# A change to a kernel

A Trainium2 kernel in Tile. Each change is traced through the code before it is run; then its result is given, and at the end why.

## The reference

~~~python
import numpy as np
import jax
import jax.numpy as jnp
def _softmax(x, axis=-1):
    return jax.nn.softmax(x, axis=axis)
def _gelu(x):
    return jax.nn.gelu(x, approximate=True)
def _silu(x):
    return jax.nn.silu(x)
def _sigmoid(x):
    return jax.nn.sigmoid(x)
def _layernorm(x, axis=-1, eps=1e-05):
    m = jnp.mean(x, axis=axis, keepdims=True)
    v = jnp.var(x, axis=axis, keepdims=True)
    return (x - m) / jnp.sqrt(v + eps)
def _scatter_add(tgt, idx, src, axis=0):
    return tgt.at[idx].add(src)
def _segment_sum(src, seg, n):
    return jax.ops.segment_sum(src, seg, n)
kernel_name = 'mk_macaron_d1_jaxref_r8_032874'
def setup_inputs(seed: int=0):
    np.random.seed(seed)
    _w = jnp.asarray
    def _L0_attn_setup():
        import jax, jax.numpy as jnp
        import numpy as np
        BATCH, SEQ, D_MODEL, N_HEADS, D_HEAD = (2, 256, 256, 16, 128)
        ATTN_SCALE = np.sqrt(D_HEAD).astype(np.float32)
        IGNORE = jnp.float32(-100000.0)
        key = jax.random.key(seed)
        ks = jax.random.split(key, 5)
        init = 1.0 / np.sqrt(D_MODEL)
        return {'x': jax.random.normal(ks[0], (BATCH, SEQ, D_MODEL), jnp.float32), 'W_Q': jax.random.normal(ks[1], (N_HEADS, D_MODEL, D_HEAD), jnp.float32) * init, 'W_K': jax.random.normal(ks[2], (N_HEADS, D_MODEL, D_HEAD), jnp.float32) * init, 'W_V': jax.random.normal(ks[3], (N_HEADS, D_MODEL, D_HEAD), jnp.float32) * init, 'W_O': jax.random.normal(ks[4], (N_HEADS, D_HEAD, D_MODEL), jnp.float32) * init, 'b_Q': jnp.zeros((N_HEADS, D_HEAD), jnp.float32), 'b_K': jnp.zeros((N_HEADS, D_HEAD), jnp.float32), 'b_V': jnp.zeros((N_HEADS, D_HEAD), jnp.float32), 'b_O': jnp.zeros((D_MODEL,), jnp.float32)}
    _L0_attn_in = _L0_attn_setup()
    def _L0_ffn_setup():
        import jax, jax.numpy as jnp
        import numpy as np
        H = 256
        E = 8
        TOP_K = 2
        I_MOE = 176
        I_SH = 704
        BS, NT = (2, 64)
        key = jax.random.key(seed)
        ks = jax.random.split(key, 7)
        s = lambda d: (1.0 / np.sqrt(d)).astype(np.float32)
        return {'hidden_states': jax.random.normal(ks[0], (BS, NT, H), jnp.float32), 'gate_w': jax.random.normal(ks[1], (E, H), jnp.float32) * s(H), 'w1': jax.random.normal(ks[2], (E, 2 * I_MOE, H), jnp.float32) * s(H), 'w2': jax.random.normal(ks[3], (E, H, I_MOE), jnp.float32) * s(I_MOE), 'shared_gate_up_w': jax.random.normal(ks[4], (2 * I_SH, H), jnp.float32) * s(H), 'shared_down_w': jax.random.normal(ks[5], (H, I_SH), jnp.float32) * s(I_SH), 'shared_gate_w': jax.random.normal(ks[6], (1, H), jnp.float32) * s(H)}
    _L0_ffn_in = _L0_ffn_setup()
    _d = {'L0_attn_x': _L0_attn_in['x'], 'L0_attn_W_Q': _L0_attn_in['W_Q'], 'L0_attn_W_K': _L0_attn_in['W_K'], 'L0_attn_W_V': _L0_attn_in['W_V'], 'L0_attn_W_O': _L0_attn_in['W_O'], 'L0_attn_b_Q': _L0_attn_in['b_Q'], 'L0_attn_b_K': _L0_attn_in['b_K'], 'L0_attn_b_V': _L0_attn_in['b_V'], 'L0_attn_b_O': _L0_attn_in['b_O'], 'L0_ffn_gate_w': _L0_ffn_in['gate_w'], 'L0_ffn_w1': _L0_ffn_in['w1'], 'L0_ffn_w2': _L0_ffn_in['w2'], 'L0_ffn_shared_gate_up_w': _L0_ffn_in['shared_gate_up_w'], 'L0_ffn_shared_down_w': _L0_ffn_in['shared_down_w'], 'L0_ffn_shared_gate_w': _L0_ffn_in['shared_gate_w']}
    _x0 = _d['L0_attn_x']
    _d['L0_attn_x'] = jax.random.normal(jax.random.fold_in(jax.random.key(seed), 1), (4, 256, 256), dtype=_x0.dtype)
    del _x0
    return _d
def reference(L0_attn_x, L0_attn_W_Q, L0_attn_W_K, L0_attn_W_V, L0_attn_W_O, L0_attn_b_Q, L0_attn_b_K, L0_attn_b_V, L0_attn_b_O, L0_ffn_gate_w, L0_ffn_w1, L0_ffn_w2, L0_ffn_shared_gate_up_w, L0_ffn_shared_down_w, L0_ffn_shared_gate_w):
    def _L0_attn_ref(x, W_Q, W_K, W_V, W_O, b_Q, b_K, b_V, b_O):
        import jax, jax.numpy as jnp
        import numpy as np
        BATCH, SEQ, D_MODEL, N_HEADS, D_HEAD = (2, 256, 256, 16, 128)
        ATTN_SCALE = np.sqrt(D_HEAD).astype(np.float32)
        IGNORE = jnp.float32(-100000.0)
        q = jnp.einsum('bpd,hde->bphe', x, W_Q) + b_Q
        k = jnp.einsum('bpd,hde->bphe', x, W_K) + b_K
        v = jnp.einsum('bpd,hde->bphe', x, W_V) + b_V
        scores = jnp.einsum('bqhe,bkhe->bhqk', q, k) / ATTN_SCALE
        S = x.shape[1]
        causal = jnp.tril(jnp.ones((S, S), bool))
        scores = jnp.where(causal, scores, IGNORE)
        attn = jax.nn.softmax(scores, axis=-1)
        z = jnp.einsum('bkhe,bhqk->bqhe', v, attn)
        out = jnp.einsum('bqhe,hed->bqd', z, W_O) + b_O
        return out
    def _L0_ffn_ref(hidden_states, gate_w, w1, w2, shared_gate_up_w, shared_down_w, shared_gate_w):
        import jax, jax.numpy as jnp
        import numpy as np
        H = 256
        E = 8
        TOP_K = 2
        I_MOE = 176
        I_SH = 704
        BS, NT = (2, 64)
        bs, nt, h = hidden_states.shape
        x = hidden_states.reshape(-1, h)
        T = x.shape[0]
        gu = x @ shared_gate_up_w.T
        g, u = jnp.split(gu, 2, axis=-1)
        shared = jax.nn.silu(g) * u @ shared_down_w.T
        shared = jax.nn.sigmoid(x @ shared_gate_w.T) * shared
        logits = x @ gate_w.T
        probs = jax.nn.softmax(logits.astype(jnp.float32), axis=-1)
        top_w, top_i = jax.lax.top_k(probs, TOP_K)
        top_w = top_w / jnp.sum(top_w, axis=-1, keepdims=True)
        combine = jnp.zeros((T, E), top_w.dtype).at[jnp.arange(T)[:, None], top_i].set(top_w)
        gu_e = jnp.einsum('th,eih->tei', x, w1)
        ge, ue = jnp.split(gu_e, 2, axis=-1)
        he = jax.nn.silu(ge) * ue
        ye = jnp.einsum('tei,ehi->teh', he, w2)
        out = jnp.einsum('teh,te->th', ye, combine.astype(x.dtype)) + shared
        return out.reshape(bs, nt, h)
    x = L0_attn_x
    x = x + 0.5 * _L0_ffn_ref(_layernorm(x, axis=-1), L0_ffn_gate_w, L0_ffn_w1, L0_ffn_w2, L0_ffn_shared_gate_up_w, L0_ffn_shared_down_w, L0_ffn_shared_gate_w)
    x = x + _L0_attn_ref(_layernorm(x, axis=-1), L0_attn_W_Q, L0_attn_W_K, L0_attn_W_V, L0_attn_W_O, L0_attn_b_Q, L0_attn_b_K, L0_attn_b_V, L0_attn_b_O)
    x = x + 0.5 * _L0_ffn_ref(_layernorm(x, axis=-1), L0_ffn_gate_w, L0_ffn_w1, L0_ffn_w2, L0_ffn_shared_gate_up_w, L0_ffn_shared_down_w, L0_ffn_shared_gate_w)
    return x
_drawn_inputs = setup_inputs
def setup_inputs(seed=0):
    import zlib
    import numpy as np
    out = dict(_drawn_inputs(seed))
    spreads = {'L0_attn_b_Q': (0.0, 0.1),
     'L0_attn_b_K': (0.0, 0.1),
     'L0_attn_b_V': (0.0, 0.1),
     'L0_attn_b_O': (0.0, 0.1)}
    factors = {}
    for name, (base, spread) in spreads.items():
        noise = np.random.default_rng([zlib.crc32(name.encode()), seed]).standard_normal(out[name].shape)
        drawn = base * np.exp(spread * noise) if base else spread * noise
        out[name] = jnp.asarray(drawn.astype(out[name].dtype))
    for name, factor in factors.items():
        out[name] = (out[name] * factor).astype(out[name].dtype)
    return out
~~~

## The kernel

This version passes the check below.

~~~python
import math
from contextlib import ExitStack
import concourse.bass as bass
import concourse.tile as tile
from concourse import mybir
from concourse.masks import make_identity
from concourse._compat import with_exitstack
F32 = mybir.dt.float32
F32R = mybir.dt.float32r
BF16 = mybir.dt.bfloat16
I32 = mybir.dt.int32
AF = mybir.ActivationFunctionType
ALU = mybir.AluOpType
AX = mybir.AxisListType
P = 128
B, S, D = 4, 256, 256
H, DH = 16, 128
E, IM, ISH = 8, 176, 704
NT = B * S // P
TPB = 4
NB = NT // TPB
TB = TPB * P
DC = D // P
GU = 2 * IM
REST = IM - P
HALF = 64
NSC = ISH // P
GH = 2
NG = H // GH
SLOT_TILES = 2 * NT + E - 1
NEG = -1.0e30
LN_EPS = 1e-5
SCALE = 1.0 / math.sqrt(DH)
CONSTS = {
    "ident": P, "before": P, "iota": P, "mask": 3 * P, "rank": NT * E, "thr": E * NT,
    "edge": SLOT_TILES + 1, "tok": 2 * NT,
}
@with_exitstack
def tile_macaron(
    ctx: ExitStack,
    tc: tile.TileContext,
    x,
    w_route,
    w_gu,
    w_down,
    w_sgu,
    w_sdown,
    w_heads,
    b_qkv,
    b_o,
    consts,
    out,
):
    nc = tc.nc
    const = ctx.enter_context(tc.tile_pool(name="const", bufs=1))
    work = ctx.enter_context(tc.tile_pool(name="work", bufs=2))
    small = ctx.enter_context(tc.tile_pool(name="small", bufs=1))
    psum = ctx.enter_context(tc.tile_pool(name="psum", bufs=2, space=bass.MemoryType.PSUM))
    dram = ctx.enter_context(tc.tile_pool(name="dram", bufs=1, space=bass.MemoryType.DRAM))
    def ps_a(name):
        return psum.tile([P, 512], F32, tag="a", name=name, bufs=4)
    def ps_b(name):
        return psum.tile([P, 512], F32, tag="b", name=name)
    def ps_c(name):
        return psum.tile([P, 512], F32, tag="c", name=name)
    normed = dram.tile([B * S, D], F32, name="normed")
    results = dram.tile([SLOT_TILES * P, D], F32, name="results")
    def keep(name, shape, dtype=F32):
        return const.tile(list(shape), dtype, tag=name, name=name)
    def carve(area, start, shape, dtype=None):
        size = math.prod(shape)
        if dtype == BF16:
            size //= 2
        v = area[:, start : start + size]
        if dtype is not None:
            v = v.bitcast(dtype)
        if len(shape) == 2:
            v = v.rearrange("p (a b) -> p a b", b=shape[1])
        elif len(shape) == 3:
            v = v.rearrange("p (a b c) -> p a b c", b=shape[1], c=shape[2])
        return v
    W = DC * GH * DH
    m = {}
    def area(name, phase, size, dtype):
        return work.tile([P, size], dtype, tag=name, name=f"{name}_{phase}", bufs=1)
    def area_a(phase):
        t = area("area_a", phase, E * DC * GU, F32R)
        if phase != 2:
            m["w1lo"] = t.rearrange("p (e i) -> p e i", e=E)
            m["w1lo_flat"] = t
            return
        m["wqk0"] = [[carve(t, (q * 2 + i) * W, [DC, GH * DH]) for i in range(2)] for q in range(2)]
        m["wo"] = [carve(t, (4 + i) * W, [GH, D]) for i in range(2)]
        m["wv"] = [carve(t, (6 + i) * W, [DC, GH * DH]) for i in range(2)]
        m["z"] = [[carve(t, 8 * W + i * TB, [TB]) for i in range(2)]]
    def area_b(phase):
        t1 = area("area_b1", phase, 6 * TB, F32R)
        t2 = area("area_b2", phase, 5 * TB, F32 if phase == 2 else F32R)
        if phase != 2:
            m["hid"] = [carve((t1, t2)[i // 6], i % 6 * TB, [TB]) for i in range(11)]
            return
        m["wqk1"] = [[carve(t1, (q * 2 + i) * W, [DC, GH * DH]) for i in range(2)] for q in range(2)]
        m["z"].append([carve(t1, 4 * W + i * TB, [TB]) for i in range(2)])
        m["v"] = [carve(t2, 2 * b * TB, [TPB, GH * DH]) for b in range(2)]
        m["aT"] = [carve(t2, 4 * TB, [3 * P])]
    def area_c(phase):
        t1 = area("area_c1", phase, 2688, F32 if phase == 2 else F32R)
        t2 = area("area_c2", phase, 1536, F32)
        if phase == 2:
            m["q"] = [carve(t1, b * TB, [TB]) for b in range(2)]
            m["k"] = [carve(t1, (2 + b) * TB, [TB]) for b in range(2)]
            m["aT"].append(carve(t1, 4 * TB, [3 * P]))
            m["s"] = [carve(t2, b * 3 * P, [3, P]) for b in range(4)]
            return
        m["xgT"] = [[carve(t1, (b * 2 + i) * D, [DC, P]) for i in range(2)] for b in range(3)]
        m["hT"] = [carve(t1, 1536 + b * 384, [2, P]) for b in range(3)]
        m["hL"] = [carve(t1, 1536 + b * 384 + 256, [P]) for b in range(3)]
        m["xg"] = [carve(t2, b * D, [D]) for b in range(4)]
        m["y"] = [carve(t2, 1024 + b * D, [D]) for b in range(2)]
        J = SLOT_TILES
        m["past"] = carve(t2, 0, [2 * NT, J + 1])
        m["here"] = carve(t2, 2 * NT * (J + 1), [2, 2 * NT, J], BF16)
        m["at"] = carve(t2, 1024, [2, NT, E])
    xt = [keep(f"x{blk}", [P, TPB, D]) for blk in range(NB)]
    def load_x(blk, t0, t1):
        rows = slice((blk * TPB + t0) * P, (blk * TPB + t1) * P)
        nc.sync.dma_start(xt[blk][:, t0:t1, :], x[rows, :].rearrange("(t p) d -> p t d", p=P))
    cst = keep("cst", [P, sum(CONSTS.values())])
    part, at = {}, 0
    for name, size in CONSTS.items():
        part[name] = cst[:, at : at + size]
        at += size
    ident = part["ident"]
    mask = part["mask"].rearrange("p (b k) -> p b k", k=P)
    rank = part["rank"].rearrange("p (t e) -> p t e", e=E)
    thr = part["thr"].rearrange("p (e j) -> p e j", e=E)
    tok = part["tok"].rearrange("p (i t) -> p i t", i=2)
    def split(raw, hi, lo, lo_eng=None):
        nc.scalar.copy(hi, raw)
        (lo_eng or nc.vector).tensor_tensor(lo, raw, hi, ALU.subtract)
    def staged(name, shape, src, queue):
        t = work.tile(shape, F32, tag="stage", name=name, bufs=3)
        queue.dma_start(t, src)
        return t
    half = keep("half", [P, TPB])
    nc.gpsimd.memset(half, -0.5)
    wr = [keep(f"wr{i}", [P, DC, P], F32R) for i in range(2)]
    for i in range(2):
        nc.gpsimd.memset(wr[i].bitcast(F32), 0.0)
    def router_weights():
        raw = staged("wr_raw", [P, DC, E + 1], w_route, nc.sync)
        split(raw, wr[0][:, :, : E + 1], wr[1][:, :, : E + 1])
    wsgu = [keep(f"wsgu{i}", [P, 11, DC, P], F32R) for i in range(2)]
    def sgu_weights(c):
        n = slice(c, min(c + 2, 11))
        raw = staged(f"sgu{c}", [P, n.stop - n.start, DC, P], w_sgu[:, n], nc.sync)
        split(raw, wsgu[0][:, n], wsgu[1][:, n])
    wsdown = [keep(f"wsdown{i}", [P, NSC + 1, D], F32R) for i in range(2)]
    def sdown_weights(c):
        n = slice(c, c + 2)
        raw = staged(f"sdown{c}", [P, 2, D], w_sdown[:, n], nc.sync)
        split(raw, wsdown[0][:, n], wsdown[1][:, n])
    one8 = keep("one8", [P, E])
    nc.gpsimd.memset(one8, 1.0)
    ones = keep("ones", [P, P], BF16)
    nc.gpsimd.memset(ones, 1.0)
    hid = [keep(f"hid{i}", [P, 2 * P]) for i in range(2)]
    for t in hid:
        nc.gpsimd.memset(t[:, P:], 0.0)
    w1hi = keep("w1hi", [P, E, DC * GU], F32R)
    w2 = [keep(f"w2{i}", [P, E, 2, D], F32R) for i in range(2)]
    before = keep("before", [P, P], BF16)
    def gu_weights(n, e, lo_eng):
        raw = staged(f"w1_{n}_{e}", [P, DC * GU], w_gu[:, e, :], nc.sync)
        if n == 1:
            nc.scalar.copy(w1hi[:, e], raw)
        lo_eng.tensor_tensor(m["w1lo"][:, e], raw, w1hi[:, e], ALU.subtract)
    def down_weights(e, lo_eng):
        raw = staged(f"w2_{e}", [P, 2, D], w_down[e], nc.sync)
        split(raw, w2[0][:, e], w2[1][:, e], lo_eng)
    def passes(ps, ws, xs, start, stop):
        for i, (a, b) in enumerate(((0, 0), (0, 1), (1, 0))):
            nc.tensor.matmul(ps, ws[a], xs[b], start=start and i == 0, stop=stop and i == 2)
    xT = [[keep(f"xT{blk}{i}", [P, DC, TB], F32R) for i in range(2)] for blk in range(NB)]
    xn = {}
    mvs, rss = {}, {}
    def stats(blk, n, tt):
        nm = f"{n}_{blk}"
        if tt == 0:
            mvs[blk] = small.tile([P, TPB, 2], F32, tag="mv", name=f"mv_{nm}", bufs=2)
        st = small.tile([P, 6], F32, tag="st", name=f"st_{nm}_{tt}", bufs=4)
        nc.vector.bn_stats(st, xt[blk][:, tt, :])
        return lambda: nc.vector.bn_aggr(mvs[blk][:, tt, :], st)
    def root(blk, n):
        rss[blk] = rs = small.tile([P, TPB], F32, tag="rs", name=f"rs_{n}_{blk}", bufs=2)
        nc.vector.tensor_scalar(rs, mvs[blk][:, :, 1], LN_EPS, None, ALU.add)
        nc.gpsimd.tensor_tensor(rs, rs, half, ALU.pow)
    def measure(blk, n):
        for f in [stats(blk, n, tt) for tt in range(TPB)]:
            f()
        root(blk, n)
    def norm(blk, n):
        xn[n, blk] = t = work.tile([P, TPB, D], F32, tag="xn", name=f"xn_{n}_{blk}", bufs=1)
        for tt in range(TPB):
            nc.vector.tensor_scalar(
                t[:, tt, :], xt[blk][:, tt, :], mvs[blk][:, tt, 0:1], rss[blk][:, tt : tt + 1],
                ALU.subtract, ALU.mult,
            )
        if n != 2:
            nc.sync.dma_start(
                normed[blk * TB : (blk + 1) * TB, :].rearrange("(t p) d -> p t d", p=P), t
            )
    def turn(blk, n):
        pts = [ps_b(f"lnp_{n}_{blk}_{dc}") for dc in range(DC)]
        for dc in range(DC):
            for tt in range(TPB):
                nc.tensor.transpose(
                    pts[dc][:, tt * P : (tt + 1) * P], xn[n, blk][:, tt, dc * P : (dc + 1) * P], ident
                )
            nc.scalar.copy(xT[blk][0][:, dc, :], pts[dc])
            nc.vector.tensor_tensor(xT[blk][1][:, dc, :], pts[dc], xT[blk][0][:, dc, :], ALU.subtract)
    lg = {}
    lT = {}
    def stat(n, name, shape=(P, NT), dt=F32):
        return small.tile(list(shape), dt, tag=name, name=f"{name}_{n}")
    def logits(blk, n):
        pl = ps_b(f"pl_{n}_{blk}")
        for dc in range(DC):
            passes(pl, [w[:, dc, :] for w in wr], [t[:, dc, :] for t in xT[blk]], dc == 0, dc == DC - 1)
        lT[blk] = work.tile([P, TB], F32, tag="h", name=f"lT_{n}_{blk}")
        nc.vector.tensor_copy(lT[blk][: E + 1, :], pl[: E + 1, :])
    def logits_turn(blk, n):
        if blk == 0:
            lg[n] = stat(n, "lg", (P, NT, E + 1))
        pt = ps_b(f"plt_{n}_{blk}")
        for tt in range(TPB):
            nc.tensor.transpose(
                pt[:, tt * 16 : tt * 16 + E + 1], lT[blk][: E + 1, tt * P : (tt + 1) * P],
                ident[: E + 1, : E + 1],
            )
        nc.vector.tensor_copy(
            lg[n][:, blk * TPB : (blk + 1) * TPB, :],
            pt[:, : TPB * 16].rearrange("p (t e) -> p t e", e=16)[:, :, : E + 1],
        )
    def route(n):
        lo = lg[n][:, :, :E]
        oh = stat(n, "oh", (P, 2, NT, E))
        gates = stat(n, "gates", (P, 3, NT))
        def spread(t):
            return t.unsqueeze(2).to_broadcast([P, NT, E])
        def first_max(src, k, oh_k):
            m = stat(n, f"m{k}")
            nc.vector.tensor_reduce(m, src, AX.X, ALU.max)
            eq = stat(n, "eq", (P, NT, E))
            nc.vector.tensor_tensor(eq, src, spread(m), ALU.is_equal)
            nc.vector.tensor_mul(eq, eq, rank)
            r = stat(n, "r")
            nc.vector.tensor_reduce(r, eq, AX.X, ALU.max)
            nc.vector.tensor_tensor(oh_k, eq, spread(r), ALU.is_equal)
            return m
        m1 = first_max(lo, 1, oh[:, 0])
        rest = stat(n, "rest", (P, NT, E))
        nc.vector.scalar_tensor_tensor(rest, oh[:, 0], -3.0e38, lo, ALU.mult, ALU.add)
        m2 = first_max(rest, 2, oh[:, 1])
        both = stat(n, "both", (P, NT + 1, E), BF16)
        nc.vector.memset(both[:, NT, :], 0.0)
        nc.vector.tensor_tensor(both[:, :NT, :], oh[:, 0], oh[:, 1], ALU.add)
        nc.vector.tensor_sub(gates[:, 0, :], m1, m2)
        nc.vector.tensor_sub(gates[:, 1, :], m2, m1)
        nc.vector.tensor_copy(gates[:, 2, :], lg[n][:, :, E])
        nc.scalar.activation(gates, gates, AF.Tanh, scale=0.5)
        nc.vector.tensor_scalar(gates, gates, 0.25, 0.25, ALU.mult, ALU.add)
        yield gates, None, None
        pr = ps_b(f"pr_{n}")
        nc.tensor.matmul(
            pr[:, : (NT + 1) * E], before, both.rearrange("p t e -> p (t e)"), start=True, stop=False
        )
        for t in range(NT):
            nc.tensor.matmul(
                pr[:, (t + 1) * E : (NT + 1) * E].rearrange("p (t e) -> p t e", e=E),
                ones,
                both[:, t : t + 1, :].to_broadcast([P, NT - t, E]),
                start=False,
                stop=t == NT - 1,
            )
        rk = stat(n, "rk", (P, NT + 1, E))
        nc.vector.tensor_copy(rk, pr[:, : (NT + 1) * E].rearrange("p (t e) -> p t e", e=E))
        more = stat(n, "more", (P, E, NT))
        nc.vector.tensor_tensor(
            more, rk[:, NT, :].unsqueeze(2).to_broadcast([P, E, NT]), thr, ALU.is_gt
        )
        nt_e = stat(n, "nt_e", (P, E))
        nc.vector.tensor_reduce(nt_e, more, AX.X, ALU.add)
        end = stat(n, "end", (P, E))
        nc.vector.tensor_tensor_scan(end, one8, nt_e, 0.0, ALU.mult, ALU.add)
        first = stat(n, "first", (P, E))
        nc.vector.tensor_sub(first, end, nt_e)
        nc.vector.scalar_tensor_tensor(
            rk[:, :NT, :], first.unsqueeze(1).to_broadcast([P, NT, E]), float(P), rk[:, :NT, :],
            ALU.mult, ALU.add,
        )
        atk = m["at"]
        nc.vector.tensor_tensor(
            atk, oh, rk[:, :NT, :].unsqueeze(1).to_broadcast([P, 2, NT, E]), ALU.mult
        )
        slot = stat(n, "slot", (P, 2 * NT))
        nc.vector.tensor_reduce(slot, atk.rearrange("p k t e -> p (k t) e"), AX.X, ALU.add)
        J = SLOT_TILES
        past = m["past"]
        nc.vector.tensor_tensor(
            past,
            slot.unsqueeze(2).to_broadcast([P, 2 * NT, J + 1]),
            part["edge"].unsqueeze(1).to_broadcast([P, 2 * NT, J + 1]),
            ALU.is_ge,
        )
        tiles = stat(n, "tiles", (P, 2 * NT))
        nc.vector.tensor_reduce(tiles, past, AX.X, ALU.add)
        place = stat(n, "place", (P, 2 * NT))
        nc.vector.scalar_tensor_tensor(place, tiles, -float(P), slot, ALU.mult, ALU.add)
        nc.vector.tensor_scalar(place, place, float(P), None, ALU.add)
        yield gates, None, None
        nc.vector.tensor_tensor(past[:, :, :J], past[:, :, :J], past[:, :, 1:], ALU.subtract)
        here = m["here"]
        for i in range(2):
            for k in range(2):
                ts = slice(k * NT, (k + 1) * NT)
                nc.vector.tensor_tensor(
                    here[:, i, ts, :], past[:, ts, :J],
                    tok[:, i, :].unsqueeze(2).to_broadcast([P, NT, J]), ALU.mult,
                )
        lanes = work.tile([P, 2 * NT, P], BF16, tag="xn", name=f"lanes_{n}", bufs=1)
        for k in range(2):
            ts = slice(k * NT, (k + 1) * NT)
            nc.vector.tensor_tensor(
                lanes[:, ts, :],
                place[:, ts].unsqueeze(2).to_broadcast([P, NT, P]),
                part["iota"].unsqueeze(1).to_broadcast([P, NT, P]),
                ALU.is_equal,
            )
        yield gates, None, None
        pi = ps_b(f"pi_{n}")
        for t in range(2 * NT):
            nc.tensor.matmul(
                pi[:, : 2 * J].rearrange("p (i j) -> p i j", i=2),
                lanes[:, t, :], here[:, :, t, :], start=t == 0, stop=t == 2 * NT - 1,
            )
        token = stat(n, "token", (P, J), I32)
        with nc.allow_low_precision("whole numbers below 1024"):
            nc.vector.tensor_reduce(
                token, pi[:, : 2 * J].rearrange("p (i j) -> p j i", i=2), AX.X, ALU.add
            )
        done = stat(n, "done", (1, J, E))
        nc.vector.tensor_scalar(end[0:1], end[0:1], float(P), None, ALU.mult)
        nc.vector.tensor_tensor(
            done, end[0:1].unsqueeze(1).to_broadcast([1, J, E]),
            part["edge"][0:1, :J].unsqueeze(2).to_broadcast([1, J, E]), ALU.is_le,
        )
        ex = stat(n, "ex", (1, J))
        nc.vector.tensor_reduce(ex, done, AX.X, ALU.add)
        expert = stat(n, "expert", (1, J), I32)
        nc.vector.tensor_scalar(expert, ex, float(E - 1), None, ALU.min)
        slot_i = stat(n, "slot_i", (P, 2 * NT), I32)
        nc.vector.tensor_copy(slot_i, slot)
        yield gates, (expert, token), slot_i
    def fetch(j, token):
        nc.gpsimd.indirect_dma_start(
            out=m["xg"][j % 4],
            out_offset=None,
            in_=normed[:, :],
            in_offset=bass.IndirectOffsetOnAxis(ap=token[:, j : j + 1], axis=0),
            bounds_check=B * S - 1,
            oob_is_err=True,
        )
    def expert_a(n, j):
        pt = ps_b(f"pxg_{n}_{j}")
        for dc in range(DC):
            nc.tensor.transpose(
                pt[:, dc * P : (dc + 1) * P], m["xg"][j % 4][:, dc * P : (dc + 1) * P], ident
            )
        pt3 = pt[:, :D].rearrange("p (c t) -> p c t", c=DC)
        t = m["xgT"][j % 3]
        nc.scalar.copy(t[0], pt3)
        nc.vector.tensor_tensor(t[1], pt3, t[0], ALU.subtract)
    w1f = w1hi.rearrange("p e i -> p (e i)")
    w2f = [w.rearrange("p e c d -> p (e c d)") for w in w2]
    chosen = {}
    def expert_b(n, j, expert):
        chosen[j] = e = nc.tensor.value_load(expert[0:1, j : j + 1], min_val=0, max_val=E - 1)
        pg = ps_a(f"pg_{n}_{j}")
        for dc in range(DC):
            cols = bass.ds(e * (DC * GU) + dc * GU, GU)
            passes(
                pg[:, :GU], [t[:, dc, :] for t in m["xgT"][j % 3]], [w1f[:, cols], m["w1lo_flat"][:, cols]],
                dc == 0, dc == DC - 1,
            )
        sl = work.tile([P, IM], F32, tag="sl", name=f"sl_{n}_{j}")
        nc.scalar.activation(sl, pg[:, :IM], AF.Silu)
        h = hid[j % 2]
        nc.vector.tensor_mul(h[:, :P], sl[:, :P], pg[:, IM : IM + P])
        nc.vector.tensor_mul(
            h[:, P:].rearrange("p (i r) -> p i r", i=2)[:, :, :REST],
            sl[:, P:].unsqueeze(1).to_broadcast([P, 2, REST]),
            pg[:, IM + P : GU].unsqueeze(1).to_broadcast([P, 2, REST]),
        )
    def expert_c(n, j):
        ph = ps_c(f"ph_{n}_{j}")
        for c in range(2):
            nc.tensor.transpose(
                ph[:, c * P : (c + 1) * P], hid[j % 2][:, c * P : (c + 1) * P], ident
            )
        t = m["hT"][j % 3]
        nc.scalar.copy(t.rearrange("p c t -> p (c t)"), ph[:, : 2 * P])
        nc.vector.tensor_tensor(m["hL"][j % 3], ph[:, :P], t[:, 0, :], ALU.subtract)
        nc.vector.tensor_tensor(t[HALF:, 1, :], ph[HALF:, P : 2 * P], t[HALF:, 1, :], ALU.subtract)
    def expert_d(n, j):
        e = chosen[j]
        py = ps_a(f"py_{n}_{j}")
        at = [bass.ds(e * (2 * D) + c * D, D) for c in range(2)]
        t = m["hT"][j % 3]
        passes(py[:, :D], (t[:, 0, :], m["hL"][j % 3]), [w[:, at[0]] for w in w2f], True, False)
        for i in range(2):
            nc.tensor.matmul(py[:, :D], t[:, 1, :], w2f[i][:, at[1]], start=False, stop=i == 1)
        nc.scalar.copy(m["y"][j % 2], py[:, :D])
        nc.sync.dma_start(results[j * P : (j + 1) * P, :], m["y"][j % 2])
    back = {}
    def fetch_back(t, n, slot):
        for k in range(2):
            if t < 2:
                g = m["xg"][2 * t + k]
            else:
                g = work.tile([P, D], F32, tag="back", name=f"back_{n}_{t}_{k}", bufs=4)
            back[t, k] = g
            nc.gpsimd.indirect_dma_start(
                out=g,
                out_offset=None,
                in_=results[:, :],
                in_offset=bass.IndirectOffsetOnAxis(
                    ap=slot[:, k * NT + t : k * NT + t + 1], axis=0
                ),
                bounds_check=SLOT_TILES * P - 1,
                oob_is_err=True,
            )
    def combine(t, gates):
        xx = xt[t // TPB][:, t % TPB, :]
        for k in range(2):
            nc.vector.scalar_tensor_tensor(
                xx, back[t, k], gates[:, k, t : t + 1], xx, ALU.mult, ALU.add
            )
    def shared_up(blk, n):
        xs = xT[blk]
        for i, c in enumerate((NSC, *range(NSC))):
            nm = f"{n}_{blk}_{c}"
            last = c == NSC
            ps = []
            for k in range(1 if last else 2):
                p = ps_a(f"psh_{nm}_{k}")
                for dc in range(DC):
                    passes(
                        p, [w[:, 2 * c + k, dc, :] for w in wsgu], [t[:, dc, :] for t in xs],
                        dc == 0, dc == DC - 1,
                    )
                ps.append(p)
                if k == 0 and not last:
                    yield
            h = work.tile([P, TB], F32, tag="h", name=f"h_{nm}")
            hi = m["hid"][0 if last else 2 * c + 1]
            if last:
                up = slice(HALF, P)
                nc.scalar.activation(h[up], ps[0][:HALF], AF.Silu)
                nc.vector.tensor_mul(h[up], h[up], ps[0][up])
                nc.vector.tensor_copy(hi[up], h[up])
                nc.scalar.copy(hi[:HALF], hi[up])
                nc.vector.tensor_tensor(hi[up], h[up], hi[up], ALU.subtract)
            else:
                nc.scalar.activation(h, ps[0], AF.Silu)
                nc.vector.tensor_mul(h, h, ps[1])
                split(h, hi, m["hid"][2 * c + 2])
            yield
    def shared_down(blk, n, tt, gates):
        cols = slice(tt * P, (tt + 1) * P)
        po = ps_c(f"pso_{n}_{blk}_{tt}")
        for i in range(2):
            nc.tensor.matmul(
                po[:, :D], m["hid"][0][:, cols], wsdown[i][:, NSC, :], start=i == 0, stop=False
            )
        for c in range(NSC):
            passes(
                po[:, :D], [t[:, cols] for t in m["hid"][2 * c + 1 : 2 * c + 3]],
                [w[:, c, :] for w in wsdown], False, c == NSC - 1,
            )
        xx = xt[blk][:, tt, :]
        t = blk * TPB + tt
        nc.vector.scalar_tensor_tensor(xx, po[:, :D], gates[:, 2, t : t + 1], xx, ALU.mult, ALU.add)
    bqkv = keep("bqkv", [P, 3, H])
    bq, bk, bv = (bqkv[:, i, :] for i in range(3))
    bo = keep("bo", [P, D])
    def biases():
        nc.sync.dma_start(bqkv, b_qkv)
        nc.sync.dma_start(bo, b_o.partition_broadcast(P))
    raws = {}
    def load_head(g, name):
        raws[name] = staged(f"w{name}_raw{g}", [P, 2, GH * DH], w_heads[g, "qkvo".index(name)], nc.sync)
    def split_head(g, name):
        w = {"q": m[f"wqk{g % 2}"][0], "k": m[f"wqk{g % 2}"][1], "v": m["wv"], "o": m["wo"]}[name]
        split(raws[name], w[0], w[1], nc.gpsimd)
    units = [(g, blk, j) for g in range(NG) for blk in range(NB) for j in range(GH)]
    def project(i, name):
        g, blk, j = units[i]
        h = g * GH + j
        w = m[f"wqk{g % 2}"]["qk".index(name)]
        pp = ps_a(f"p{name}_{blk}_{h}")
        for dc in range(DC):
            passes(
                pp, [t[:, dc, j * DH : (j + 1) * DH] for t in w], [t[:, dc, :] for t in xT[blk]],
                dc == 0, dc == DC - 1,
            )
        if name == "q":
            nc.scalar.activation(m["q"][i % 2], pp, AF.Identity, bias=bq[:, h : h + 1])
        else:
            nc.vector.tensor_scalar(m["k"][i % 2], pp, bk[:, h : h + 1], None, ALU.add)
    def values(i, b):
        g, blk, _ = units[i]
        pv = ps_a(f"pv_{blk}_{g}_{b}")
        for k in range(2):
            cols = slice((2 * b + k) * P, (2 * b + k + 1) * P)
            for dc in range(DC):
                passes(
                    pv[:, k * GH * DH : (k + 1) * GH * DH], [t[:, dc, cols] for t in xT[blk]],
                    [w[:, dc, :] for w in m["wv"]], dc == 0, dc == DC - 1,
                )
        nc.scalar.copy(
            m["v"][i // GH % 2][:, 2 * b : 2 * b + 2, :], pv.rearrange("p (t e) -> p t e", t=2)
        )
    sums = {}
    def scores(i, b):
        o = b * S
        nm = f"{i}_{b}"
        q, k = m["q"][i % 2], m["k"][i % 2]
        ps = ps_b(f"ps_{nm}")
        nc.tensor.matmul(ps[:, 0:P], q[:, o : o + P], k[:, o : o + P], start=True, stop=True)
        nc.tensor.matmul(ps[:, P : 3 * P], q[:, o + P : o + S], k[:, o : o + S], start=True, stop=True)
        s = m["s"][(2 * i + b) % 4]
        flat = s.rearrange("p b k -> p (b k)")
        mflat = mask.rearrange("p b k -> p (b k)")
        mx = small.tile([P, 2], F32, tag="mx", name=f"mx_{nm}", bufs=4)
        parts = (slice(0, P), slice(P, 3 * P))
        for r, cols in enumerate(parts):
            nc.vector.tensor_tensor_reduce(
                out=flat[:, cols], in0=ps[:, cols], in1=mflat[:, cols], scale=1.0, scalar=NEG,
                op0=ALU.add, op1=ALU.max, accum_out=mx[:, r : r + 1],
            )
        nc.vector.tensor_scalar(mx, mx, -SCALE, None, ALU.mult)
        sums[b] = sm = small.tile([P, 2], F32, tag="sums", name=f"sums_{nm}", bufs=4)
        for r, cols in enumerate(parts):
            nc.scalar.activation(
                flat[:, cols], flat[:, cols], AF.Exp, bias=mx[:, r : r + 1], scale=SCALE,
                accum_out=sm[:, r : r + 1],
            )
    def soften(i, b):
        flat = m["s"][(2 * i + b) % 4].rearrange("p b k -> p (b k)")
        nc.vector.reciprocal(sums[b], sums[b])
        for r, cols in enumerate((slice(0, P), slice(P, 3 * P))):
            nc.vector.tensor_scalar(flat[:, cols], flat[:, cols], sums[b][:, r : r + 1], None, ALU.mult)
    def turn_scores(i, b):
        pt = ps_c(f"pt_{i}_{b}")
        for r in range(3):
            nc.tensor.transpose(pt[:, r * P : (r + 1) * P], m["s"][(2 * i + b) % 4][:, r, :], ident)
        a = m["aT"][b]
        if b == 0:
            nc.scalar.copy(a, pt[:, : 3 * P])
        else:
            nc.vector.tensor_copy(a, pt[:, : 3 * P])
    def weigh(i):
        g, blk, j = units[i]
        h = g * GH + j
        pz = ps_a(f"pz_{i}")
        v = m["v"][i // GH % 2]
        for b in range(2):
            o = b * S
            a = m["aT"][b]
            vs = [v[:, 2 * b + k, j * DH : (j + 1) * DH] for k in range(2)]
            nc.tensor.matmul(pz[:, o : o + S], vs[0], a[:, : 2 * P], start=True, stop=False)
            nc.tensor.matmul(pz[:, o + P : o + S], vs[1], a[:, 2 * P :], start=False, stop=True)
        zi = m["z"][j]
        nc.scalar.activation(zi[0], pz, AF.Identity, bias=bv[:, h : h + 1])
        nc.vector.scalar_tensor_tensor(zi[1], pz, bv[:, h : h + 1], zi[0], ALU.add, ALU.subtract)
    def project_out(i, b):
        g, blk, _ = units[i]
        po = ps_a(f"po_{blk}_{g}_{b}")
        for k in range(2):
            cols = slice((2 * b + k) * P, (2 * b + k + 1) * P)
            for j in range(GH):
                passes(
                    po[:, k * D : (k + 1) * D], [t[:, cols] for t in m["z"][j]],
                    [w[:, j, :] for w in m["wo"]], j == 0, j == GH - 1,
                )
        xx = xt[blk][:, 2 * b : 2 * b + 2, :].rearrange("p t d -> p (t d)")
        nc.vector.tensor_add(xx, po, xx)
    def attention_step(i, extra=()):
        extra = dict(extra)
        def do(k):
            for f in extra.get(k, ()):
                f()
        j = units[i][2]
        nxt = i + 1 if i + 1 < len(units) else None
        scores(i, 0)
        scores(i, 1)
        do(0)
        if nxt:
            project(nxt, "q")
        soften(i, 0)
        do(1)
        if nxt:
            project(nxt, "k")
        soften(i, 1)
        do(2)
        def others(b):
            if j == 0 and i > 0:
                project_out(i - 2, b)
            elif j == 1 and nxt:
                values(nxt, b)
        others(0)
        turn_scores(i, 0)
        turn_scores(i, 1)
        do(3)
        others(1)
        do(4)
        weigh(i)
        do(5)
    def add_bo(blk):
        nc.vector.tensor_add(xt[blk], xt[blk], bo.unsqueeze(1).to_broadcast([P, TPB, D]))
    def up_then_down(blk, n, state):
        yield from shared_up(blk, n)
        for tt in range(TPB):
            shared_down(blk, n, tt, state["gates"])
            yield
    def weave(main, steps, plan):
        for i in range(steps):
            if next(main, main) is main:
                break
            for f in plan.get(i, ()):
                f()
    def ffn(n, ahead, plan, tail_plan):
        state = {}
        def routing():
            if "steps" not in state:
                state["steps"] = route(n)
            state["gates"], tiles, state["slot"] = next(state["steps"])
            if tiles:
                state["expert"], state["token"] = tiles
        def first_fetches():
            for j in range(4):
                fetch(j, state["token"])
        act = {
            "measure": lambda blk: measure(blk, n),
            "norm": lambda blk: norm(blk, n),
            "turn": lambda blk: turn(blk, n),
            "logits": lambda blk: logits(blk, n),
            "lturn": lambda blk: logits_turn(blk, n),
            "route": lambda _: routing(),
            "fetch": lambda _: first_fetches(),
            "a": lambda j: expert_a(n, j),
        }
        def planned(plan):
            return {
                k: [f if callable(f) else (lambda f=f: act[f[0]](f[1])) for f in fs]
                for k, fs in plan.items()
            }
        count = 11 + TPB
        weave(up_then_down(0, n, state), count, planned(plan))
        rest = up_then_down(1, n, state)
        weave(rest, ahead, {k - count: v for k, v in planned(plan).items()})
        J = SLOT_TILES
        for j in range(J + 2):
            if j + 4 < J:
                fetch(j + 4, state["token"])
            if j < J:
                expert_b(n, j, state["expert"])
            if 1 <= j <= J:
                expert_c(n, j - 1)
            if j + 2 < J:
                expert_a(n, j + 2)
            if j >= 2:
                expert_d(n, j - 2)
        weave(rest, count, tail_plan(state))
    def also(plan, more):
        for k, fs in more:
            plan.setdefault(k, []).extend(fs)
        return plan
    def heads(g, *names):
        return [lambda n=n: load_head(g, n) for n in names]
    def splits(g, *names):
        return [lambda n=n: split_head(g, n) for n in names]
    for area_x in (area_a, area_b, area_c):
        area_x(1)
    load_x(0, 0, 2)
    load_x(0, 2, 4)
    measure(0, 1)
    nc.sync.dma_start(cst[:, :P], consts[:, :P])
    sgu_weights(10)
    router_weights()
    norm(0, 1)
    sgu_weights(0)
    load_x(1, 0, 4)
    nc.sync.dma_start(cst[:, P:], consts[:, P:])
    turn(0, 1)
    def tail1(state):
        gates, slot = state["gates"], state["slot"]
        def come(t):
            combine(t, gates)
            stats(t // TPB, 2, t % TPB)()
        state1.update(state, come=come)
        area_a(2)
        for t in range(TPB):
            fetch_back(t, 1, slot)
        return {
            0: heads(0, "q", "k", "v"),
            1: splits(0, "q"),
            2: splits(0, "k"),
            3: [lambda: come(0), *splits(0, "v"), *heads(0, "o")],
            5: [lambda: come(1)],
            6: splits(0, "o"),
            7: [lambda: come(2)],
            8: [lambda: come(3), lambda: root(0, 2)],
            9: [lambda: [fetch_back(TPB + t, 1, slot) for t in range(TPB)], lambda: norm(0, 2)],
            10: [lambda: turn(0, 2)],
        }
    state1 = {}
    plan = {
        0: [("measure", 1)],
        1: [lambda: sgu_weights(2), ("norm", 1)],
        2: [("turn", 1), ("logits", 0)],
        3: [lambda: sgu_weights(4), ("lturn", 0)],
        4: [("logits", 1)],
        5: [lambda: sgu_weights(6), ("lturn", 1)],
        6: [("route", 0), lambda: nc.vector.tensor_copy(before, part["before"])],
        7: [lambda: sgu_weights(8)],
        8: [("route", 0), lambda: sdown_weights(4)],
        9: [("route", 0), lambda: sdown_weights(0)],
        10: [lambda: sdown_weights(2)],
        12: [("route", 0), ("fetch", 0), biases],
        16: [("a", 0)],
        17: [("a", 1)],
    }
    also(plan, [(3 + e, [lambda e=e: gu_weights(1, e, nc.gpsimd)]) for e in range(E)])
    also(plan, [(8 + e, [lambda e=e: down_weights(e, nc.vector)]) for e in range(E)])
    ffn(1, 3, plan, tail1)
    area_b(2)
    area_c(2)
    project(0, "q")
    project(0, "k")
    values(0, 0)
    for tt in range(TPB):
        state1["come"](TPB + tt)
    root(1, 2)
    values(0, 1)
    last = len(units) - 1
    for i in range(last + 1):
        g, r = divmod(i, 4)
        extra = {}
        if i == 0:
            extra = {1: [lambda: norm(1, 2)], 3: [lambda: turn(1, 2)], 5: [lambda: add_bo(0)]}
        if i == 1:
            extra = {5: [lambda: add_bo(1)]}
        if g + 1 < NG:
            also(extra, {
                0: [(2, heads(g + 1, "q", "k")), (5, splits(g + 1, "q"))],
                1: [(2, splits(g + 1, "k")), (5, heads(g + 1, "v"))],
                2: [(2, splits(g + 1, "v"))],
                3: [],
            }[r])
        if g > 0 and r == 0:
            also(extra, [(4, heads(g, "o"))])
        if g > 0 and r == 1:
            also(extra, [(1, splits(g, "o"))])
        if i == last:
            extra = {
                2: [lambda: measure(0, 3)], 4: [lambda: norm(0, 3)], 5: [lambda: turn(0, 3)]
            }
        attention_step(i, extra)
    for b in range(2):
        project_out(last - 1, b)
    for area_x in (area_a, area_b, area_c):
        area_x(3)
    def tail3(state):
        gates, slot = state["gates"], state["slot"]
        def finish(t):
            combine(t, gates)
            if t < TPB:
                write(t)
        for t in range(NT):
            fetch_back(t, 3, slot)
        return {
            3: [lambda: finish(0)],
            5: [lambda: finish(1)],
            7: [lambda: finish(2)],
            8: [lambda: finish(3)],
            9: [lambda: finish(4)],
            10: [lambda: write(4), lambda: finish(5)],
            11: [lambda: write(5), lambda: finish(6)],
            12: [lambda: write(6), lambda: finish(7)],
            13: [lambda: write(7)],
        }
    def write(t):
        nc.sync.dma_start(out[t * P : (t + 1) * P, :], xt[t // TPB][:, t % TPB, :])
    plan = {
        0: [("measure", 1)],
        1: [("logits", 0)],
        2: [("norm", 1)],
        3: [("lturn", 0)],
        4: [("turn", 1)],
        5: [("logits", 1)],
        6: [("lturn", 1)],
        7: [("route", 0)],
        9: [("route", 0)],
        10: [("route", 0)],
        13: [("route", 0), ("fetch", 0)],
        15: [("a", 0), ("a", 1)],
    }
    also(plan, [(e, [lambda e=e: gu_weights(3, e, nc.gpsimd)]) for e in range(E)])
    ffn(3, 1, plan, tail3)
def kernel(**inputs):
    import numpy as np
    import concourse.bacc as bacc
    from concourse.bass_utils import run_bass_kernel_spmd
    a = {n.removeprefix("L0_"): np.asarray(v) for n, v in inputs.items()}
    w1 = a["ffn_w1"].transpose(2, 0, 1)
    w1 = w1.reshape(DC, P, E, GU).transpose(1, 2, 0, 3)
    sgu = a["ffn_shared_gate_up_w"]
    g, u = sgu[:ISH], sgu[ISH:]
    n = NSC * P
    chunks = np.stack([g[:n].reshape(NSC, P, D), u[:n].reshape(NSC, P, D)], axis=1)
    sgu = np.concatenate([chunks.reshape(2 * n, D), g[n:], u[n:]], axis=0)
    sgu = sgu.reshape(2 * NSC + 1, P, DC, P).transpose(3, 0, 2, 1)
    route = np.concatenate([a["ffn_gate_w"], a["ffn_shared_gate_w"]], axis=0)
    w2 = a["ffn_w2"].transpose(0, 2, 1)
    rest = np.pad(w2[:, P:], ((0, 0), (0, HALF - REST), (0, 0)))
    down = np.stack([w2[:, :P], np.concatenate([rest, rest], axis=1)], axis=2)
    sdown = a["ffn_shared_down_w"].T
    sdown = np.concatenate([sdown, sdown[n:]], axis=0).reshape(NSC + 1, P, D).transpose(1, 0, 2)
    heads = [
        a[f"attn_W_{n}"].reshape(NG, GH, DC, P, DH).transpose(0, 3, 2, 1, 4).reshape(NG, P, DC, GH * DH)
        for n in "QKV"
    ]
    heads.append(a["attn_W_O"].reshape(NG, GH, DH, D).transpose(0, 2, 1, 3))
    heads = np.stack(heads, axis=1)
    arrays = {
        "x": a["attn_x"].reshape(B * S, D),
        "w_route": route.T.reshape(DC, P, E + 1).transpose(1, 0, 2),
        "w_gu": w1.reshape(P, E, DC * GU),
        "w_down": down,
        "w_sgu": sgu,
        "w_sdown": sdown,
        "w_heads": heads,
        "b_qkv": np.stack([a[f"attn_b_{n}"].T for n in "QKV"], axis=1),
        "b_o": a["attn_b_O"],
    }
    row = np.arange(P)
    consts = {
        "ident": np.eye(P),
        "before": row[:, None] < row[None, :],
        "iota": np.tile(row, (P, 1)),
        "mask": np.concatenate([NEG * (row[:, None] < row[None, :] - o) for o in (0, P, 0)], axis=1),
        "rank": np.tile(E - np.arange(E), (P, NT)),
        "thr": np.tile(P * np.arange(NT), (P, E)),
        "edge": np.tile(P * np.arange(SLOT_TILES + 1), (P, 1)),
        "tok": np.concatenate([row[:, None].repeat(NT, axis=1), np.tile(P * np.arange(NT), (P, 1))], axis=1),
    }
    arrays["consts"] = np.concatenate([consts[n] for n in CONSTS], axis=1).astype(np.float32)
    arrays = {f"in_{n}": np.ascontiguousarray(v) for n, v in arrays.items()}
    nc = bacc.Bacc("TRN2", target_bir_lowering=False, num_devices=1)
    args = [
        nc.dram_tensor(n, v.shape, mybir.dt.from_np(v.dtype), kind="ExternalInput").ap()
        for n, v in arrays.items()
    ]
    out = nc.dram_tensor("out", (B * S, D), F32, kind="ExternalOutput").ap()
    with tile.TileContext(nc) as tc:
        tile_macaron(tc, *args, out)
    r = run_bass_kernel_spmd(nc, [arrays], core_ids=[0])
    return r.results[0]["out"].reshape(B, S, D)
~~~

## The check

Each version is built for the chip and then run in the instruction-level simulator with its race detector on. The run must end, and the outputs must be finite and agree with the reference within bounds. A version can fail by a data race, a semaphore race, a deadlock, NaN or inf, wrong values, a read of memory that it has not written, or a refusal by the build. The simulator fills memory that was never written with NaN and refuses most reads of bytes that still belong to an earlier tile. Tile gives a tile its slot at its first write; tiles of one tag take their slots in the order in which the code first writes them, while other ready work may be reordered; a deadlock over slots is found when the kernel is built. The race detector takes semaphore waits and drains, with what follows from them, as order. Queue order serves between TensorE's matmuls and transposes, except in the row-tile case below; on another engine it does not order a compute instruction's write after an earlier compute instruction's read, whatever the distance. It also counts as data races, when nothing orders them, two engines on one PSUM bank and 32-partition quadrant, reads included; two matmuls from different row tiles of one tiling mode into one bank and quadrant; and two Pool instructions in which different Q7 cores both read or both write the same 16 partitions, the cores being counted from each operand's start partition. A wait on an engine's compute instruction covers its earlier compute instructions. Most reads of SBUF or PSUM bytes last written under another tensor's name are refused, padding included.

## Change 1, to the kernel above

~~~diff
--- before.py
+++ after.py
@@ -385,7 +385,15 @@
     w2f = [w.rearrange("p e c d -> p (e c d)") for w in w2]
     chosen = {}
     def expert_b(n, j, expert):
-        chosen[j] = e = nc.tensor.value_load(expert[0:1, j : j + 1], min_val=0, max_val=E - 1)
+        if j % 4 == 0:
+            n4 = min(4, SLOT_TILES - j)
+            _, vals = nc.values_load_multi_w_load_instructions(
+                expert[0:1, j : j + n4], engines=[mybir.EngineType.PE], min_val=0, max_val=E - 1,
+                skip_runtime_bounds_check_because="a count of ones, cut at E - 1",
+            )
+            for k in range(n4):
+                chosen[j + k] = vals[k]
+        e = chosen[j]
         pg = ps_a(f"pg_{n}_{j}")
         for dc in range(DC):
             cols = bass.ds(e * (DC * GU) + dc * GU, GU)
@@ -755,6 +763,8 @@
     root(1, 2)
     values(0, 1)
     last = len(units) - 1
+    attn_order = tc.manual_schedule(engines={mybir.EngineType.PE, mybir.EngineType.DVE, mybir.EngineType.Activation})
+    attn_order.__enter__()
     for i in range(last + 1):
         g, r = divmod(i, 4)
         extra = {}
@@ -778,6 +788,7 @@
                 2: [lambda: measure(0, 3)], 4: [lambda: norm(0, 3)], 5: [lambda: turn(0, 3)]
             }
         attention_step(i, extra)
+    attn_order.__exit__(None, None, None)
     for b in range(2):
         project_out(last - 1, b)
     for area_x in (area_a, area_b, area_c):
@@ -793,13 +804,12 @@
         return {
             3: [lambda: finish(0)],
             5: [lambda: finish(1)],
-            7: [lambda: finish(2)],
-            8: [lambda: finish(3)],
-            9: [lambda: finish(4)],
-            10: [lambda: write(4), lambda: finish(5)],
-            11: [lambda: write(5), lambda: finish(6)],
-            12: [lambda: write(6), lambda: finish(7)],
-            13: [lambda: write(7)],
+            6: [lambda: finish(2)],
+            7: [lambda: finish(3)],
+            8: [lambda: finish(4), lambda: write(4)],
+            9: [lambda: finish(5), lambda: write(5)],
+            10: [lambda: finish(6), lambda: write(6)],
+            11: [lambda: finish(7), lambda: write(7)],
         }
     def write(t):
         nc.sync.dma_start(out[t * P : (t + 1) * P, :], xt[t // TPB][:, t % TPB, :])
@@ -817,8 +827,8 @@
         13: [("route", 0), ("fetch", 0)],
         15: [("a", 0), ("a", 1)],
     }
-    also(plan, [(e, [lambda e=e: gu_weights(3, e, nc.gpsimd)]) for e in range(E)])
-    ffn(3, 1, plan, tail3)
+    also(plan, [(3 + e, [lambda e=e: gu_weights(3, e, nc.gpsimd)]) for e in range(E)])
+    ffn(3, 3, plan, tail3)
 def kernel(**inputs):
     import numpy as np
     import concourse.bacc as bacc
~~~

### Trace

1. The diff, hunk by hunk.
   - Hunk 1: `expert_b` replaces a per-tile `value_load` by a group load at `j % 4 == 0` into `chosen[j..j+n4-1]`, reading `expert[0:1, j:j+n4]` on PE.
   - Hunks 2 and 3: `tc.manual_schedule` for PE, DVE and Activation encloses the attention loop. It touches the order of those queues, PSUM tags a, b, c, and tags `xn`, `mv`, `rs`, `st`, `stage`, `mx`, `sums`, `area_b1`, `area_c2`.
   - Hunk 4: `tail3` moves `finish` and `write` to steps 3, 5 to 11. It touches `xt`, `xg`, the `back` tag and `out`.
   - Hunk 5: `gu_weights(3, e)` moves from plan keys 0..7 to 3..10, and `ahead` goes from 1 to 3 in the last `ffn`. It touches `area_a`, `stage`, `hid` and tags `h` and a.

2. Group load, indices. `SLOT_TILES` = 2*8 + 8 - 1 = 23. At j = 0, n4 = 4 and `chosen[0..3]` is set. At j = 8, `chosen[8..11]`. At j = 20, n4 = min(4, 3) = 3 and columns 20, 21, 22 of a (1, 23) tile are read. `expert_b` runs only for `j < J`, so no group starts at 23 or later. The read stays inside the tile.

3. Does an old value vanish before `expert_d` uses it? At loop trip j = 4, `expert_b` loads 4..7 and `expert_d(n, 2)` then takes `chosen[2]`, a separate dictionary entry. At trip 24, `expert_d(n, 22)` takes `chosen[22]`, loaded at trip 20. At most six are live (2, 3 and 4..7 at trip 4). The old form kept three live. Six values plus address expressions is a modest rise; the register allocator is not printed, so no more can be said. Ffn 3 refills every entry at its own j = 0, 4, ..., before use.

4. Who writes `expert` before the first group read? `nc.vector.tensor_scalar(expert, ex, float(E - 1), None, ALU.min)` writes all 23 columns in one instruction under the same name. `ex` counts, for each tile, the experts whose `end` is at or below its `edge`, so the value is 0..8, cut at 7. Loading four columns early therefore reads finished bytes, and skipping the runtime check loses nothing. The offset for e = 7, dc = 1 is 7*704 + 352 = 5280, plus 352 = 5632, the width of `w1f`. The operand is in SBUF, int32, partition 0, legal for a register load as the old one was. The exact return form of the builder's call is not printed.

5. Manual order: can it make a cycle over slots? Fixing three queues to code order deadlocks only if a first write waits on a release whose last access does not come earlier in the code. Tag b, two slots: `scores(i,0)` and `scores(i,1)` take both, and the masked reduce reading each bank follows immediately inside `scores`. At i = 0 `turn(1, 2)` at key 3 takes two more; both banks were read earlier. Then `scores(1,0)` waits for the copy and subtract inside `turn`, both earlier. Tag c: two `pt` tiles per step, each copied to `aT` at once. Tag a, four slots: q, k, a `project_out` or `values` pair, and `pz`, each with its reader in the same function. All waits point backward.

6. SBUF tags in the region. `xn` has one slot: `norm(1, 2)` at i = 0 follows `turn(0, 2)` from the tail; `norm(0, 3)` at i = 31 follows `turn(1, 2)`. `mv` and `rs` have two: `measure(0, 3)` reuses slots last read by `norm(0, 2)`. `m["s"]` uses (2i+b)%4, so step i+2 overwrites what `turn_scores(i, b)` read, earlier in order.

7. `stage` has three slots and Pool and the DMA queue lie outside the manual set. For i = 4 (g = 1, r = 0): key 2 loads q and k of g = 2, key 4 loads o of g = 1, key 5 splits q. That is three raws held, the limit. At i = 5, key 1 splits o, key 2 splits k, key 5 loads v; at i = 6 v is split. Before i = 4, v was split at i = 2, so all three were free. The Activation copy inside each split needs only a DMA issued earlier, and the Pool subtract needs that copy; neither needs a later item on a fixed queue. No cycle.

8. Is there a stale or early read at i = 31? `units[31]` is (7, 1, 1). `measure(0, 3)` reads `xt[0]`; block 0's last `project_out(28, b)`, with its add, is at i = 30 through `project_out(i - 2, b)`. `turn(0, 3)` writes `xT[0]`; its last readers, the block 0 projections and values, are far earlier. The Pool `pow` in `root` runs between two DVE operations and waits on the first only. The dependencies are tracked per access, so a fixed order removes none of them.

9. Step count in `tail3`. `shared_up` yields once for the first chunk and twice for each of five: 11. `shared_down` adds 4, so 15. With `ahead` = 3, `weave(rest, 3, ...)` uses steps 0..2, leaving 12 for the tail, indices 0..11. The thirteenth `next` would break out. Does a plan key fall past 11? The new plan's last key is 11, so all entries run; the old keys 12 and 13 are gone.

10. Is any row written before it is complete? Tail index i is overall step i + 3; shared down of block 1 occurs at overall 11..14, that is i = 8, 9, 10, 11 for tt = 0..3. At i = 8 the generator emits `shared_down(1, 3, 0)`, then `finish(4)`, then `write(4)`. At i = 11 it emits tt = 3, then `finish(7)`, `write(7)`. Tiles 0..3 had their shared part in the first weave and `finish` writes them itself. All eight outputs are written once, after their adds.

11. `back` buffers: t = 0, 1 use `xg`; t = 2..7 make 12 tiles over four slots. The gathers for t = 4 wait on `combine(2)` at key 6, and those for t = 6 on `combine(4)` at key 8. `combine` waits only on its own gathers, `gates` and `xt`. The chain runs forward and closes.

12. `ahead` = 3: which state stays open across the experts? Step 0 finishes the half chunk into `hid[0]`; step 1 yields after the first PSUM tile of c = 0; step 2 makes the second, the silu, product and split into `hid[1]`, `hid[2]`. Stopping there leaves no tag a slot held. `hid` sits in `area_b1`, which the experts do not touch, and block 0's shared down, its earlier reader, ends at step 14 of the first weave. Key 15 becomes 0, so both `expert_a` calls still run.

13. Moved `gu_weights`: keys 3..10 lie inside the 15 steps, so all eight low parts are written before `expert_b(3, 0)`. `w1hi` keeps its phase 1 contents, and the low part is rewritten under the area's phase 3 name. Routing uses keys 7, 9, 10, 13, four calls for four yields, with the fetch after the last.

14. Weighing: the riskiest new access is the grouped register read, closed by the single full-width write of `expert` in step 4; the next is the fixed queue order, closed by every slot wait pointing backward. What remains is the unprinted builder behaviour of the two calls. The forecast is a pass.

Verdict before the run: it passes the check (chance of passing: 84 in 100).

### Result

The version passed the check.

## Why change 1 passed

A near version produced NaN or inf:

~~~text
output 0 (4, 256, 256): relative error nan (under 2e-2 is asked for); farthest at (3, 0, 0): nan for 4.94468879699707; 65536 of 262144 elements are not finite
~~~

From that version to this one:

~~~diff
--- before.py
+++ after.py
@@ -388,5 +388,8 @@
         if j % 4 == 0:
             n4 = min(4, SLOT_TILES - j)
-            _, vals = nc.values_load_multi_w_load_instructions(expert[0:1, j : j + n4], engines=[mybir.EngineType.PE], min_val=0, max_val=E - 1)
+            _, vals = nc.values_load_multi_w_load_instructions(
+                expert[0:1, j : j + n4], engines=[mybir.EngineType.PE], min_val=0, max_val=E - 1,
+                skip_runtime_bounds_check_because="a count of ones, cut at E - 1",
+            )
             for k in range(n4):
                 chosen[j + k] = vals[k]
@@ -802,11 +805,10 @@
             3: [lambda: finish(0)],
             5: [lambda: finish(1)],
-            7: [lambda: finish(2)],
-            8: [lambda: finish(3)],
-            9: [lambda: finish(4)],
-            10: [lambda: write(4), lambda: finish(5)],
-            11: [lambda: write(5), lambda: finish(6)],
-            12: [lambda: write(6), lambda: finish(7)],
-            13: [lambda: write(7)],
+            6: [lambda: finish(2)],
+            7: [lambda: finish(3)],
+            8: [lambda: finish(4), lambda: write(4)],
+            9: [lambda: finish(5), lambda: write(5)],
+            10: [lambda: finish(6), lambda: write(6)],
+            11: [lambda: finish(7), lambda: write(7)],
         }
     def write(t):
~~~

The easiest place to break was the length of the last weave. `up_then_down` yields 11 + 4 = 15 times. With `ffn(3, 3, plan, tail3)` three are spent before the experts, so the tail gets 12, indices 0 to 11. In `weave`, `if next(main, main) is main: break` then ends the loop, and any plan key above 11 is silently skipped.

The line that keeps it right is `11: [lambda: finish(7), lambda: write(7)],` with `write(6)` at key 10: every output tile is completed and stored by index 11. At index 8 + tt the generator emits `shared_down(1, 3, tt)` first, so each `write` follows both parts of its sum.

The near version kept `12: [lambda: write(6), lambda: finish(7)],` and `13: [lambda: write(7)],`. Those keys never ran, so tiles 6 and 7 of `out` were not stored: 2 × 128 × 256 = 65536 elements, the message's count. They form batch 3, where the message puts its farthest element, (3, 0, 0). The check's rule that unwritten memory holds NaN supplies the value. With `ffn(3, 1, …)` in the starting kernel, 14 indices remained, so keys 12 and 13 ran.

The deciding rule comes from the code: a plan key must be below the remaining yields. The bounds-check argument explains none of those missing rows.

On a chip. No chip run of this version is shown, and a pass in the simulator leaves that open.

The trace in hindsight. The forecast was right. Step 9 decided it: 15 yields less 3 leaves keys 0 to 11, and "the old keys 12 and 13 are gone" names the near version's fault. Step 10 closes the order within each key. The recounts hold: 23 tiles, a last group of 3, 5280 + 352 = 5632, 12 `back` tiles over four slots. No step's conclusion is false, but step 7's "needs only a DMA issued earlier" is too narrow: the Activation copy also waits for the earlier matmuls that read the weights it overwrites, such as `m["wv"]`, and those too lie earlier in the code. Step 12's placing of `hid` in `area_b1` holds for the entries it names; from index 6 on, `m["hid"]` lies in `area_b2`. Step 14 ranked the register read as riskiest, though the near run shows the plan keys were the place that broke. Steps 3 and 4 left the register allocator and the builder's return form open, and step 14 left both builder calls open; the pass settles them for the build and simulator.

To carry over. When a change moves generator steps earlier and the remaining loop stops at exhaustion, recount the remaining yields and check that every plan key, above all those that store outputs, lies below that count.
